# A change to a kernel

A Trainium2 kernel in Tile for eight cores. Each change is traced through the code before it is run; then its result is given, and at the end why.

## The inputs

From the reference program:

~~~python
kernel_name = 'mk_adj_ffn_d1_adj_r2_58db5b'
~~~

The reference program's inputs, by name, type and shape, before any split over the cores:

~~~text
x: bfloat16 [16, 512, 256]
adj: bfloat16 [16, 512, 512]
L0_gnn_W1: bfloat16 [512, 256]
L0_gnn_b1: bfloat16 [512]
L0_gnn_gamma: bfloat16 [512]
L0_gnn_beta: bfloat16 [512]
L0_gnn_W2: bfloat16 [256, 512]
L0_gnn_b2: bfloat16 [256]
L0_ffn_router_w: bfloat16 [256, 4]
L0_ffn_router_b: bfloat16 [4]
L0_ffn_expert_w: bfloat16 [4, 256, 256]
L0_ffn_expert_b: bfloat16 [4, 256]
L0_ffn_out_w: bfloat16 [256, 256]
L0_ffn_out_b: bfloat16 [256]
L0_ffn_norm_w: bfloat16 [256]
~~~

## The kernel

This version passes the check below.

~~~python
import concourse.bass as bass
import concourse.tile as tile
from concourse import mybir
from concourse.replica_groups import get_cc_xor_peer_info
F32 = mybir.dt.float32
BF = mybir.dt.bfloat16
ALU = mybir.AluOpType
ACT = mybir.ActivationFunctionType
AX = mybir.AxisListType
ALL = ("core_a", "core_b", "hbm")
def input_shard_spec():
    return {"x": (ALL, None, None), "adj": (ALL, None, None)}
def kernel(tc, ins, outs):
    nc = tc.nc
    out = outs[0]
    x, adj = ins["x"], ins["adj"]
    v, s, g, pe = nc.vector, nc.scalar, nc.gpsimd, nc.tensor
    with (
        tc.tile_pool(name="const", bufs=1) as cp,
        tc.tile_pool(name="work", bufs=2) as wp,
        tc.tile_pool(name="small", bufs=2) as sp,
        tc.tile_pool(name="unit", bufs=1) as up,
        tc.psum_pool(name="ps", bufs=4) as pp,
    ):
        ring = [0]
        def bank(shape, dt=F32):
            return pp.tile(shape, dt, tag=f"b{ring[0]}", name="b")
        xs, adjs = [], []
        for n in range(2):
            xs.append(cp.tile([128, 4, 256], BF, name=f"x{n}"))
            adjs.append(cp.tile([128, 4, 512], BF, name=f"adj{n}"))
        w1 = cp.tile([128, 4, 256], BF, name="w1")
        w2 = cp.tile([128, 2, 512], BF, name="w2")
        ew = cp.tile([128, 2, 4, 256], BF, name="ew")
        ow = cp.tile([128, 2, 256], BF, name="ow")
        rw = cp.tile([128, 2, 4], BF, name="rw")
        b1c = cp.tile([128, 4], BF, name="b1c")
        ew0 = cp.tile([128, 4, 256], BF, name="ew0")
        gam = cp.tile([128, 512], BF, name="gam")
        bet = cp.tile([128, 512], BF, name="bet")
        b2b = cp.tile([128, 256], BF, name="b2b")
        rbb = cp.tile([128, 4], BF, name="rbb")
        obb = cp.tile([128, 256], BF, name="obb")
        nwb = cp.tile([128, 256], BF, name="nwb")
        def row(name):
            t = ins[name]
            return t[:].rearrange("(o f) -> o f", o=1).partition_broadcast(128)
        s.preload_act_table_set("silu_and_others")
        warm = cp.tile([128, 512], BF, name="warm")
        v.memset(warm[:], 0.0)
        wps = bank([128, 512])
        for _ in range(11):
            pe.matmul(wps[:], lhsT=warm[:, 0:128], rhs=warm[:], start=True, stop=True)
        adj0 = adj[0].rearrange("(p j) d -> p j d", j=4)
        nc.sync.dma_start(out=xs[0][:], in_=x[0].rearrange("(p j) d -> p j d", j=4))
        for jj in range(2):
            nc.sync.dma_start(out=adjs[0][:, 2 * jj:2 * jj + 2, :], in_=adj0[:, 2 * jj:2 * jj + 2, :])
        nc.sync.dma_start(out=xs[1][:], in_=x[1].rearrange("(p j) d -> p j d", j=4))
        nc.sync.dma_start(out=adjs[1][:], in_=adj[1].rearrange("(p j) d -> p j d", j=4))
        nc.sync.dma_start(out=w1[:], in_=ins["L0_gnn_W1"][:, :].rearrange("(a p) d -> p a d", p=128))
        nc.sync.dma_start(out=w2[:], in_=ins["L0_gnn_W2"][:, :].rearrange("(a p) d -> p a d", p=128))
        nc.sync.dma_start(out=b1c[:], in_=ins["L0_gnn_b1"][:].rearrange("(a p) -> p a", p=128))
        nc.sync.dma_start(out=gam[:], in_=row("L0_gnn_gamma"))
        nc.sync.dma_start(out=bet[:], in_=row("L0_gnn_beta"))
        nc.sync.dma_start(out=b2b[:], in_=row("L0_gnn_b2"))
        rtw = ins["L0_ffn_router_w"]
        exw = ins["L0_ffn_expert_w"]
        nc.sync.dma_start(out=rw[:, 0, :], in_=rtw[0:128, :])
        nc.sync.dma_start(out=rw[0:127, 1, :], in_=rtw[129:256, :])
        nc.sync.dma_start(out=rw[127:128, 1, :], in_=ins["L0_ffn_router_b"][:].rearrange("(o e) -> o e", o=1))
        nc.sync.dma_start(out=rbb[:], in_=rtw[128:129, :].partition_broadcast(128))
        nc.sync.dma_start(out=ew[:, 0, :, :], in_=exw[:, 0:128, :].rearrange("e p h -> p e h"))
        nc.sync.dma_start(out=ew[0:127, 1, :, :], in_=exw[:, 129:256, :].rearrange("e p h -> p e h"))
        nc.sync.dma_start(out=ew[127:128, 1, :, :], in_=ins["L0_ffn_expert_b"][:, :].rearrange("(o e) h -> o e h", o=1))
        nc.sync.dma_start(out=ew0[:], in_=exw[:, 128:129, :].rearrange("e o h -> o e h").partition_broadcast(128))
        nc.sync.dma_start(out=ow[:], in_=ins["L0_ffn_out_w"][:, :].rearrange("(a p) h -> p a h", p=128))
        nc.sync.dma_start(out=obb[:], in_=row("L0_ffn_out_b"))
        nc.sync.dma_start(out=nwb[:], in_=row("L0_ffn_norm_w"))
        xfs = []
        for i in range(5):
            t = cp.tile([128, 2, 258], BF, name=f"xf_{i}")
            v.memset(t[:, :, 256:257], 1.0)
            xfs.append(t)
        ident = cp.tile([128, 128], BF, name="ident")
        g.memset(ident[:], 0.0)
        g.affine_select(
            out=ident[:], in_=ident[:], compare_op=ALU.not_equal, fill=1.0, base=0,
            pattern=[[-1, 128]], channel_multiplier=1,
        )
        onec = cp.tile([128, 1], BF, name="onec")
        v.memset(onec[:], 1.0)
        mhalf = cp.tile([128, 4], F32, name="mhalf")
        v.memset(mhalf[:], -0.5)
        thr = cp.tile([128, 4, 4], F32, name="thr")
        v.memset(thr[:], 0.0)
        for i in range(4):
            v.memset(thr[:, i, i:i + 1], 1.0)
            if i:
                v.memset(thr[:, i, 0:i], -1.2e-38)
        def rsqrt(dst, src, arg, eps, op0=ALU.max, eng=v):
            w = dst.shape[-1]
            t = sp.tile([128, w], F32, name=f"rsq_t{w}")
            eng.tensor_scalar(out=t[:], in0=src, scalar1=arg, scalar2=eps, op0=op0, op1=ALU.add)
            return lambda lo, hi: g.tensor_tensor(out=dst[:, lo:hi], in0=t[:, lo:hi], in1=mhalf[:, lo:hi], op=ALU.pow)
        st_ = [dict(), dict()]
        def on(n, f, *args):
            ring[0] = n
            return f(n, *args)
        def adj_h(n):
            hs = wp.tile([128, 4, 512], BF, name="hs")
            for j in range(4):
                v.tensor_scalar(out=hs[:, j, :], in0=adjs[n][:, j, :], scalar1=0.0, scalar2=None, op0=ALU.not_equal)
            ht = wp.tile([128, 4, 512], BF, name="ht")
            tps = []
            for kk in range(2):
                tp = bank([128, 2, 512], BF)
                for k2 in range(2):
                    k = 2 * kk + k2
                    for j in range(4):
                        pe.transpose(out=tp[:, k2, j * 128:(j + 1) * 128], in_=hs[:, j, k * 128:(k + 1) * 128],
                                     identity=ident[:])
                if kk == 0:
                    s.copy(out=ht[:, 0:2, :], in_=tp[:])
                tps.append(tp)
            cps = bank([128, 8])
            for k in range(4):
                for j in range(4):
                    pe.matmul(cps[:, k:k + 1], lhsT=hs[:, j, k * 128:(k + 1) * 128], rhs=onec[:],
                              start=(j == 0), stop=(j == 3))
                pe.matmul(cps[:, 4 + k:5 + k], lhsT=adjs[n][:, 0, k * 128:(k + 1) * 128], rhs=ident[:, 0:1],
                          start=True, stop=True)
            st_[n].update(hs=hs, ht=ht, cps=cps, tp=tps[1])
        def adj_t(n):
            ht, cps = st_[n]["ht"], st_[n]["cps"]
            be = sp.tile([128, 4], F32, name="be")
            wc = sp.tile([128, 4, 2], BF, name="wc")
            g.memset(wc[:], 1.0)
            v.tensor_copy(out=ht[:, 2:4, :], in_=st_[n]["tp"][:])
            v.tensor_copy(out=wc[:, :, 0], in_=cps[:, 4:8])
            v.tensor_scalar(out=be[:], in0=cps[:, 0:4], scalar1=1.0, scalar2=None, op0=ALU.max)
            v.reciprocal(out=be[:], in_=be[:])
            st_[n].update(be=be, wc=wc)
        def ln1_stats(n):
            st = sp.tile([128, 4, 6], F32, name="st_a")
            mv = sp.tile([128, 4, 2], F32, name="mv_a")
            rs = sp.tile([128, 4], F32, name="rs_a")
            for j in range(4):
                v.bn_stats(out=st[:, j, :], in_=xs[n][:, j, :])
            for j in range(4):
                v.bn_aggr(out=mv[:, j, :], in_=st[:, j, :])
            rsqrt(rs[:], mv[:, :, 1], 0.0, 1e-5)(0, 4)
            st_[n].update(mv=mv, rs=rs)
        def ln1_norm(n):
            mv, rs = st_[n]["mv"], st_[n]["rs"]
            xl = wp.tile([128, 4, 256], BF, name="xln")
            for j in range(4):
                v.tensor_scalar(
                    out=xl[:, j, :], in0=xs[n][:, j, :], scalar1=mv[:, j, 0:1], scalar2=rs[:, j:j + 1],
                    op0=ALU.subtract, op1=ALU.mult,
                )
            st_[n].update(xl=xl)
        def deg(n):
            ht, wc = st_[n]["ht"], st_[n]["wc"]
            dps = bank([128, 4, 2])
            for j in range(4):
                for k in range(4):
                    pe.matmul(dps[:, j, :], lhsT=ht[:, k, j * 128:(j + 1) * 128], rhs=wc[:, k, :],
                              start=(k == 0), stop=(k == 3))
            d0 = sp.tile([128, 4], F32, name="d0")
            v.tensor_scalar(out=d0[:], in0=dps[:, :, 0], scalar1=1.2e-38, scalar2=None, op0=ALU.max)
            v.reciprocal(out=d0[:], in_=d0[:])
            dnc = sp.tile([128, 4], F32, name="dnc")
            v.scalar_tensor_tensor(out=dnc[:], in0=dps[:, :, 0], scalar=0.0, in1=d0[:], op0=ALU.is_gt, op1=ALU.mult)
            dnh = sp.tile([128, 4], BF, name="dnh")
            v.tensor_copy(out=dnh[:], in_=dnc[:])
            kap = sp.tile([128, 4], F32, name="kap")
            v.tensor_tensor(out=kap[:], in0=dps[:, :, 1], in1=dnc[:], op=ALU.mult)
            dbp = bank([128, 512])
            for j in range(4):
                pe.matmul(dbp[:, j * 128:(j + 1) * 128], lhsT=dnh[:, j:j + 1].to_broadcast([128, 128]), rhs=ident[:],
                          start=True, stop=True)
            db = wp.tile([128, 512], BF, name="db")
            s.copy(out=db[:], in_=dbp[:])
            st_[n].update(dn=dnc, db=db, kap=kap)
        def xbias(n):
            xbt = wp.tile([128, 4, 256], BF, name="xb")
            for j in range(4):
                g.tensor_tensor(out=xbt[:, j, :], in0=xs[n][:, j, :], in1=b2b[:], op=ALU.add)
                g.tensor_tensor(out=xbt[:, j, :], in0=xbt[:, j, :], in1=st_[n]["xl"][:, j, :], op=ALU.add)
            st_[n].update(xb=xbt)
        def xbias2(n):
            xbt, kap = st_[n]["xb"], st_[n]["kap"]
            t = wp.tile([128, 4, 256], BF, name="kbw")
            for j in range(4):
                g.tensor_scalar(out=t[:, j, :], in0=bWb[:], scalar1=kap[:, j:j + 1], scalar2=None, op0=ALU.mult)
                g.tensor_tensor(out=xbt[:, j, :], in0=xbt[:, j, :], in1=t[:, j, :], op=ALU.add)
        def edges(n, src):
            hs, be = st_[n]["hs"], st_[n]["be"]
            ms = wp.tile([128, 4, 256], BF, name="ms")
            for kk in range(2):
                mp = bank([128, 2, 256])
                for k2 in range(2):
                    k = 2 * kk + k2
                    for j in range(4):
                        pe.matmul(mp[:, k2, :], lhsT=hs[:, j, k * 128:(k + 1) * 128], rhs=src[:, j, :],
                                  start=(j == 0), stop=(j == 3))
                for k2 in range(2):
                    k = 2 * kk + k2
                    s.activation(out=ms[:, k, :], in_=mp[:, k2, :], func=ACT.Copy, scale=be[:, k:k + 1])
            return ms
        w1t = cp.tile([128, 2, 512], BF, name="w1t")
        w2t = cp.tile([128, 4, 256], BF, name="w2t")
        bWb = cp.tile([128, 256], F32, name="bWb")
        def weights1():
            tp = bank([128, 2, 512], BF)
            for d in range(2):
                for a in range(4):
                    pe.transpose(out=tp[:, d, a * 128:(a + 1) * 128], in_=w1[:, a, d * 128:(d + 1) * 128],
                                 identity=ident[:])
            s.copy(out=w1t[:], in_=tp[:])
        def weights2():
            w2g = cp.tile([128, 2, 512], F32, name="w2g")
            w2b = cp.tile([128, 2, 512], BF, name="w2b")
            sm = cp.tile([128, 2], F32, name="w2sum")
            bw = cp.tile([128, 2], F32, name="w2bw")
            w2c = cp.tile([128, 2, 512], BF, name="w2c")
            r512 = 512.0 ** 0.5
            for a in range(2):
                v.scalar_tensor_tensor(out=w2g[:, a, :], in0=w2[:, a, :], scalar=r512, in1=gam[:], op0=ALU.mult,
                                       op1=ALU.mult, accum_out=sm[:, a:a + 1])
            on(0, conv1_nodes)
            for a in range(2):
                v.scalar_tensor_tensor(out=w2b[:, a, :], in0=w2[:, a, :], scalar=1.0, in1=bet[:], op0=ALU.mult,
                                       op1=ALU.mult, accum_out=bw[:, a:a + 1])
            v.tensor_scalar(out=sm[:], in0=sm[:], scalar1=1.0 / 512, scalar2=None, op0=ALU.mult)
            for a in range(2):
                v.tensor_scalar(out=w2c[:, a, :], in0=w2g[:, a, :], scalar1=sm[:, a:a + 1], scalar2=None,
                                op0=ALU.subtract)
            bwh = cp.tile([128, 2], BF, name="w2bwh")
            v.tensor_copy(out=bwh[:], in_=bw[:])
            st_[0].update(w2c=w2c, bwh=bwh)
        def weights3():
            w2c, bwh = st_[0]["w2c"], st_[0]["bwh"]
            tp2 = bank([128, 4, 256], BF)
            for h in range(4):
                for a in range(2):
                    pe.transpose(out=tp2[:, h, a * 128:(a + 1) * 128], in_=w2c[:, a, h * 128:(h + 1) * 128],
                                 identity=ident[:])
            s.copy(out=w2t[:], in_=tp2[:])
            bp = bank([128, 256])
            for a in range(2):
                pe.matmul(bp[:, a * 128:(a + 1) * 128], lhsT=bwh[:, a:a + 1].to_broadcast([128, 128]), rhs=ident[:],
                          start=True, stop=True)
            s.copy(out=bWb[:], in_=bp[:])
        def conv1_edges(n):
            st_[n].update(ms=edges(n, st_[n]["xl"]))
        def conv1_nodes(n):
            ht, ms = st_[n]["ht"], st_[n]["ms"]
            tt = wp.tile([128, 2, 512], BF, name="tt")
            for d in range(2):
                tps = bank([128, 512])
                for k in range(4):
                    pe.matmul(tps[:], lhsT=ms[:, k, d * 128:(d + 1) * 128], rhs=ht[:, k, :],
                              start=(k == 0), stop=(k == 3))
                v.tensor_tensor(out=tt[:, d, :], in0=tps[:], in1=st_[n]["db"][:], op=ALU.mult)
            st_[n].update(tt=tt)
        def hidden(n):
            tt = st_[n]["tt"]
            rt = wp.tile([128, 4, 512], BF, name="rt")
            sq = wp.tile([128, 4, 512], BF, name="sq")
            for h in range(4):
                zp = bank([128, 512])
                for d in range(2):
                    pe.matmul(zp[:], lhsT=w1t[:, d, h * 128:(h + 1) * 128], rhs=tt[:, d, :],
                              start=(d == 0), stop=(d == 1))
                s.activation(out=rt[:, h, :], in_=zp[:], func=ACT.Relu, bias=b1c[:, h:h + 1])
                v.tensor_tensor(out=sq[:, h, :], in0=rt[:, h, :], in1=rt[:, h, :], op=ALU.mult)
            stp = bank([128, 8])
            for j in range(4):
                for h in range(4):
                    pe.matmul(stp[:, j:j + 1], lhsT=rt[:, h, j * 128:(j + 1) * 128], rhs=onec[:],
                              start=(h == 0), stop=(h == 3))
            for j in range(4):
                for h in range(4):
                    pe.matmul(stp[:, 4 + j:5 + j], lhsT=sq[:, h, j * 128:(j + 1) * 128], rhs=onec[:],
                              start=(h == 0), stop=(h == 3))
            mu = sp.tile([128, 4], F32, name="mu")
            m2 = sp.tile([128, 4], F32, name="m2")
            v.tensor_copy(out=mu[:], in_=stp[:, 0:4])
            v.scalar_tensor_tensor(out=m2[:], in0=mu[:], scalar=-1.0 / 512, in1=mu[:], op0=ALU.mult, op1=ALU.mult)
            v.tensor_tensor(out=m2[:], in0=stp[:, 4:8], in1=m2[:], op=ALU.add)
            rs = sp.tile([128, 4], F32, name="rsg")
            powr = rsqrt(rs[:], m2[:], 0.0, 512e-5)
            powr(0, 2)
            powr(2, 4)
            y0 = wp.tile([128, 4, 256], BF, name="y0")
            for jj in range(2):
                yp = bank([128, 2, 256])
                for j2 in range(2):
                    j = 2 * jj + j2
                    for h in range(4):
                        pe.matmul(yp[:, j2, :], lhsT=rt[:, h, j * 128:(j + 1) * 128], rhs=w2t[:, h, :],
                                  start=(h == 0), stop=(h == 3))
                for j2 in range(2):
                    j = 2 * jj + j2
                    s.activation(out=y0[:, j, :], in_=yp[:, j2, :], func=ACT.Copy, scale=rs[:, j:j + 1])
            st_[n].update(y0=y0)
        def conv2(n):
            ht = st_[n]["ht"]
            ms = edges(n, st_[n]["y0"])
            x2 = []
            for jj in range(2):
                xj = wp.tile([128, 2, 256], BF, name=f"x2_{jj}")
                op_ = bank([128, 2, 256])
                for j2 in range(2):
                    j = 2 * jj + j2
                    for k in range(4):
                        pe.matmul(op_[:, j2, :], lhsT=ht[:, k, j * 128:(j + 1) * 128], rhs=ms[:, k, :],
                                  start=(k == 0), stop=(k == 3))
                for j2 in range(2):
                    j = 2 * jj + j2
                    v.scalar_tensor_tensor(out=xj[:, j2, :], in0=op_[:, j2, :], scalar=st_[n]["dn"][:, j:j + 1],
                                           in1=st_[n]["xb"][:, j, :], op0=ALU.mult, op1=ALU.add)
                x2.append(xj)
            st_[n].update(x2=x2)
        class Unit:
            def __init__(self, i, n, chunks, res, off):
                self.i, self.n, self.chunks, self.nj, self.res, self.off = i, n, chunks, len(chunks), res, off
                self.t = f"u{i}"
            def x2(self, j):
                c = self.chunks[j]
                return st_[self.n]["x2"][c // 2][:, c % 2, :]
        def route(n, u):
            nj, t = u.nj, u.t
            xf = xfs[u.i]
            u.xf = xf
            st = sp.tile([128, nj, 6], F32, name=f"st_b{t}")
            mv = sp.tile([128, nj, 2], F32, name=f"mv_b{t}")
            rs = sp.tile([128, nj], F32, name=f"rs_b{t}")
            for j in range(nj):
                v.bn_stats(out=st[:, j, :], in_=u.x2(j))
            for j in range(nj):
                v.bn_aggr(out=mv[:, j, :], in_=st[:, j, :])
            rsqrt(rs[:], mv[:, :, 1], 0.0, 1e-5)(0, nj)
            for j in range(nj):
                v.tensor_scalar(out=xf[:, j, 0:256], in0=u.x2(j), scalar1=mv[:, j, 0:1], scalar2=rs[:, j:j + 1],
                                op0=ALU.subtract, op1=ALU.mult)
            tp = bank([128, 2, nj * 128], BF)
            xt = up.tile([128, 2, nj * 128], BF, name=f"xt{t}")
            for j in range(nj):
                for d in range(2):
                    pe.transpose(out=tp[:, d, j * 128:(j + 1) * 128], in_=xf[:, j, d * 129:d * 129 + 128],
                                 identity=ident[:])
            s.copy(out=xt[:], in_=tp[:])
            u.xt = xt
            lp = bank([128, nj, 8])
            for j in range(nj):
                for d in range(2):
                    pe.matmul(lp[:, j, :], lhsT=xt[:, d, j * 128:(j + 1) * 128], rhs=rw2[:, d, :],
                              start=(d == 0), stop=(d == 1))
            L = sp.tile([128, nj, 4], F32, name=f"L{t}")
            llo = sp.tile([128, nj, 4], F32, name=f"llo{t}")
            v.tensor_copy(out=llo[:], in_=lp[:, :, 4:8])
            v.tensor_tensor(out=L[:], in0=lp[:, :, 0:4], in1=llo[:], op=ALU.add)
            D = sp.tile([128, nj, 4, 4], F32, name=f"D{t}")
            v.tensor_tensor(out=D[:], in0=L[:].unsqueeze(2).to_broadcast([128, nj, 4, 4]),
                            in1=L[:].unsqueeze(3).to_broadcast([128, nj, 4, 4]), op=ALU.subtract)
            v.tensor_tensor(out=D[:], in0=D[:], in1=thr[:].unsqueeze(1).to_broadcast([128, nj, 4, 4]), op=ALU.is_gt)
            rank = sp.tile([128, nj, 4], F32, name=f"rank{t}")
            v.tensor_reduce(out=rank[:], in_=D[:], axis=AX.X, op=ALU.add)
            sl = sp.tile([128, nj, 4], F32, name=f"sl{t}")
            v.scalar_tensor_tensor(out=sl[:], in0=rank[:], scalar=1.5, in1=L[:], op0=ALU.is_lt, op1=ALU.mult)
            S = sp.tile([128, nj], F32, name=f"S{t}")
            v.tensor_reduce(out=S[:], in_=sl[:], axis=AX.X, op=ALU.add)
            th = sp.tile([128, nj, 4], F32, name=f"th{t}")
            v.scalar_tensor_tensor(out=th[:], in0=S[:].unsqueeze(2).to_broadcast([128, nj, 4]), scalar=-0.5, in1=L[:],
                                   op0=ALU.mult, op1=ALU.add)
            sel = sp.tile([128, nj, 4], F32, name=f"sel{t}")
            v.tensor_scalar(out=sel[:], in0=rank[:], scalar1=1.5, scalar2=None, op0=ALU.is_lt)
            s.activation(out=th[:], in_=th[:], func=ACT.Tanh)
            mk = sp.tile([128, nj, 4], BF, name=f"mk{t}")
            v.scalar_tensor_tensor(out=mk[:], in0=th[:], scalar=1.0, in1=sel[:], op0=ALU.add, op1=ALU.mult)
            dg = up.tile([128, nj, 4, 128], BF, name=f"dg{t}")
            v.tensor_tensor(out=dg[:].rearrange("p j e c -> p (j e) c"),
                            in0=ident[:].unsqueeze(1).to_broadcast([128, 4 * nj, 128]),
                            in1=mk[:].rearrange("p j e -> p (j e)").unsqueeze(2).to_broadcast([128, 4 * nj, 128]),
                            op=ALU.mult)
            u.dg = dg
            xo = up.tile([128, nj, 256], BF, name=f"xo{t}")
            for j in range(nj):
                g.tensor_tensor(out=xo[:, j, :], in0=xf[:, j, 0:256], in1=obb[:], op=ALU.add)
            u.xo = xo
        def experts(n, u):
            nj, t, xt = u.nj, u.t, u.xt
            shs = []
            for j in range(nj):
                sh = up.tile([128, 4, 256], BF, name=f"sh{t}{j}")
                for ee in range(2):
                    ep = bank([128, 2, 256])
                    for d in range(2):
                        pe.matmul(ep[:], lhsT=xt[:, d, j * 128:(j + 1) * 128], rhs=ew[:, d, 2 * ee:2 * ee + 2, :],
                                  start=(d == 0), stop=(d == 1))
                    s.activation(out=sh[:, 2 * ee:2 * ee + 2, :], in_=ep[:], func=ACT.Silu)
                shs.append(sh)
            cbp = bank([128, 2, nj * 128])
            for j in range(nj):
                for hh in range(2):
                    for e in range(4):
                        pe.matmul(cbp[:, hh, j * 128:(j + 1) * 128], lhsT=shs[j][:, e, hh * 128:(hh + 1) * 128],
                                  rhs=u.dg[:, j, e, :], start=(e == 0), stop=(e == 3))
            cb = up.tile([128, 2, nj * 128], BF, name=f"cb{t}")
            s.activation(out=cb[:], in_=cbp[:], func=ACT.Copy, scale=0.5)
            fp = bank([128, nj, 256])
            pe.matmul(fp[:], lhsT=ident[:], rhs=u.xo[:], start=True, stop=False)
            for j in range(nj):
                for hh in range(2):
                    pe.matmul(fp[:, j, :], lhsT=cb[:, hh, j * 128:(j + 1) * 128], rhs=ow[:, hh, :],
                              start=False, stop=(hh == 1 and j == nj - 1))
            ys = up.tile([128, 256], BF, name=f"ys{t}")
            yn = up.tile([128, nj, 256], BF, name=f"yn{t}")
            ss = sp.tile([128, nj], F32, name=f"ss{t}")
            ri = sp.tile([128, nj], F32, name=f"ri{t}")
            for j in range(nj):
                s.activation(out=ys[:], in_=fp[:, j, :], func=ACT.Square, accum_out=ss[:, j:j + 1])
            rsqrt(ri[:], ss[:], 1.0 / 256, 1e-6, op0=ALU.mult, eng=g)(0, nj)
            for j in range(nj):
                v.scalar_tensor_tensor(out=yn[:, j, :], in0=fp[:, j, :], scalar=ri[:, j:j + 1], in1=nwb[:],
                                       op0=ALU.mult, op1=ALU.mult)
                v.tensor_tensor(out=u.res[:, u.off + j, :], in0=yn[:, j, :], in1=u.x2(j), op=ALU.add)
        rw2 = cp.tile([128, 2, 8], BF, name="rw2")
        def weights4():
            rwf = cp.tile([128, 2, 4], F32, name="rwf")
            g.tensor_copy(out=rwf[:], in_=rw[:])
            g.tensor_tensor(out=rwf[:, 0, :], in0=rwf[:, 0, :], in1=rbb[:], op=ALU.subtract)
            g.tensor_tensor(out=rwf[0:127, 1, :], in0=rwf[0:127, 1, :], in1=rbb[0:127, :], op=ALU.subtract)
            g.tensor_copy(out=rw2[:, :, 0:4], in_=rwf[:])
            g.tensor_tensor(out=rw2[:, :, 4:8], in0=rwf[:], in1=rw2[:, :, 0:4], op=ALU.subtract)
            for e in range(4):
                g.tensor_tensor(out=ew[:, 0, e, :], in0=ew[:, 0, e, :], in1=ew0[:, e, :], op=ALU.subtract)
                g.tensor_tensor(out=ew[0:127, 1, e, :], in0=ew[0:127, 1, e, :], in1=ew0[0:127, e, :], op=ALU.subtract)
        pieces = [(0, 0, 2), (0, 2, 2), (1, 0, 2), (1, 2, 1), (1, 3, 1)]
        ress = [cp.tile([128, k, 256], BF, name=f"res{i}") for i, (_, _, k) in enumerate(pieces)]
        recvs = [cp.tile([128, 7, k * 256], BF, name=f"recv{i}") for i, (_, _, k) in enumerate(pieces)]
        units = [Unit(i, n, range(c0, c0 + k), ress[i], 0) for i, (n, c0, k) in enumerate(pieces)]
        Pool, SP = mybir.EngineType.Pool, mybir.EngineType.SP
        with tc.collective(replica_groups=[list(range(8))], shared_outs=[r_[:] for r_ in recvs], sems=6) as cc:
            byrank = out[:, :, :].rearrange("(q n) (p j) d -> p n q (j d)", n=2, j=4)
            def send(i):
                n, c0, k = pieces[i]
                src = ress[i][:].rearrange("p j d -> p (j d)")
                cols = slice(256 * c0, 256 * (c0 + k))
                for arm in tc.SwitchCoreId([Pool, SP], n=512):
                    r = arm.logical % 8
                    if r == 0:
                        nc.sync.dma_start(out=byrank[:, n, 0, cols], in_=src)
                        inc = 0
                        for q in range(1, 8):
                            inc += get_cc_xor_peer_info(arm.logical % 128 + q, q, node_id_4=arm.node_id_4).peer_dma_mask.bit_count()
                        if i == 0:
                            cc.wait_entry_barrier(synchronizes=[r_[:] for r_ in recvs])
                        cc.wait_inc(cc.sems[i], inc, acquire=[recvs[i][:]])
                        nc.sync.dma_start(out=byrank[:, n, 1:8, cols], in_=recvs[i][:])
                    else:
                        info = get_cc_xor_peer_info(arm.logical % 128, r, node_id_4=arm.node_id_4)
                        cc.remote_dma(
                            recvs[i][:, r - 1, :], src, remote_sem=cc.sems[i],
                            pid=info.peer_pid, routing_id=info.peer_routing_id, dma_engine_mask=info.peer_dma_mask,
                            local_sem=cc.sems[5],
                        )
                        cc.wait_inc(cc.sems[5], info.peer_dma_mask.bit_count(), acquire_for_writing=[ress[i][:]],
                                    block_collective=(i == len(pieces) - 1))
            E = mybir.EngineType
            with tc.manual_schedule(engines={E.DVE, E.Pool}):
                on(0, ln1_stats)
                on(0, adj_h)
                on(0, ln1_norm)
                on(0, adj_t)
                on(1, ln1_stats)
                on(0, conv1_edges)
                on(1, adj_h)
                on(0, deg)
                ring[0] = 1
                weights1()
                on(1, ln1_norm)
                on(1, adj_t)
                weights2()
                on(1, conv1_edges)
                on(1, deg)
                on(1, conv1_nodes)
                on(0, xbias)
                on(1, xbias)
                weights4()
            ring[0] = 0
            weights3()
            on(0, xbias2)
            on(0, hidden)
            on(1, xbias2)
            on(1, hidden)
            on(0, conv2)
            on(1, conv2)
            on(0, route, units[0])
            on(0, route, units[1])
            on(1, route, units[2])
            on(0, experts, units[0])
            send(0)
            on(0, experts, units[1])
            send(1)
            on(1, route, units[3])
            on(1, route, units[4])
            on(1, experts, units[2])
            send(2)
            on(1, experts, units[3])
            send(3)
            on(1, experts, units[4])
            send(4)
~~~

## The check

Each version is built for the chip and then run in the instruction-level simulator with its race detector on. The run must end, and the outputs must be finite and agree with the reference within bounds. A version can fail by a data race, a semaphore race, a deadlock, NaN or inf, wrong values, a read of memory that it has not written, or a refusal by the build. The simulator fills memory that was never written with NaN and refuses most reads of bytes that still belong to an earlier tile. Tile gives a tile its slot at its first write; tiles of one tag take their slots in the order in which the code first writes them, while other ready work may be reordered; a deadlock over slots is found when the kernel is built. The race detector takes semaphore waits and drains, with what follows from them, as order. Queue order serves between TensorE's matmuls and transposes, except in the row-tile case below; on another engine it does not order a compute instruction's write after an earlier compute instruction's read, whatever the distance. It also counts as data races, when nothing orders them, two engines on one PSUM bank and 32-partition quadrant, reads included; two matmuls from different row tiles of one tiling mode into one bank and quadrant; and two Pool instructions in which different Q7 cores both read or both write the same 16 partitions, the cores being counted from each operand's start partition. A wait on an engine's compute instruction covers its earlier compute instructions. Most reads of SBUF or PSUM bytes last written under another tensor's name are refused, padding included.

## Change 1, to the kernel above

~~~diff
--- before.py
+++ after.py
@@ -192,8 +192,10 @@
             xbt, kap = st_[n]["xb"], st_[n]["kap"]
             t = wp.tile([128, 4, 256], BF, name="kbw")
             for j in range(4):
-                g.tensor_scalar(out=t[:, j, :], in0=bWb[:], scalar1=kap[:, j:j + 1], scalar2=None, op0=ALU.mult)
-                g.tensor_tensor(out=xbt[:, j, :], in0=xbt[:, j, :], in1=t[:, j, :], op=ALU.add)
+                s.activation(out=t[:, j, :], in_=bWb[:], func=ACT.Copy, scale=kap[:, j:j + 1])
+            with tc.issue_after(st_[n]["pow"]):
+                for j in range(4):
+                    g.tensor_tensor(out=xbt[:, j, :], in0=xbt[:, j, :], in1=t[:, j, :], op=ALU.add)
         def edges(n, src):
             hs, be = st_[n]["hs"], st_[n]["be"]
             ms = wp.tile([128, 4, 256], BF, name="ms")
@@ -229,9 +231,11 @@
                 v.scalar_tensor_tensor(out=w2g[:, a, :], in0=w2[:, a, :], scalar=r512, in1=gam[:], op0=ALU.mult,
                                        op1=ALU.mult, accum_out=sm[:, a:a + 1])
             on(0, conv1_nodes)
+            on(1, conv1_edges)
             for a in range(2):
                 v.scalar_tensor_tensor(out=w2b[:, a, :], in0=w2[:, a, :], scalar=1.0, in1=bet[:], op0=ALU.mult,
                                        op1=ALU.mult, accum_out=bw[:, a:a + 1])
+            on(1, deg)
             v.tensor_scalar(out=sm[:], in0=sm[:], scalar1=1.0 / 512, scalar2=None, op0=ALU.mult)
             for a in range(2):
                 v.tensor_scalar(out=w2c[:, a, :], in0=w2g[:, a, :], scalar1=sm[:, a:a + 1], scalar2=None,
@@ -275,6 +279,8 @@
                               start=(d == 0), stop=(d == 1))
                 s.activation(out=rt[:, h, :], in_=zp[:], func=ACT.Relu, bias=b1c[:, h:h + 1])
                 v.tensor_tensor(out=sq[:, h, :], in0=rt[:, h, :], in1=rt[:, h, :], op=ALU.mult)
+            if n == 0:
+                weights3()
             stp = bank([128, 8])
             for j in range(4):
                 for h in range(4):
@@ -284,15 +290,13 @@
                 for h in range(4):
                     pe.matmul(stp[:, 4 + j:5 + j], lhsT=sq[:, h, j * 128:(j + 1) * 128], rhs=onec[:],
                               start=(h == 0), stop=(h == 3))
-            mu = sp.tile([128, 4], F32, name="mu")
             m2 = sp.tile([128, 4], F32, name="m2")
-            v.tensor_copy(out=mu[:], in_=stp[:, 0:4])
-            v.scalar_tensor_tensor(out=m2[:], in0=mu[:], scalar=-1.0 / 512, in1=mu[:], op0=ALU.mult, op1=ALU.mult)
+            v.scalar_tensor_tensor(out=m2[:], in0=stp[:, 0:4], scalar=-1.0 / 512, in1=stp[:, 0:4], op0=ALU.mult, op1=ALU.mult)
             v.tensor_tensor(out=m2[:], in0=stp[:, 4:8], in1=m2[:], op=ALU.add)
             rs = sp.tile([128, 4], F32, name="rsg")
             powr = rsqrt(rs[:], m2[:], 0.0, 512e-5)
             powr(0, 2)
-            powr(2, 4)
+            st_[n]["pow"] = powr(2, 4).ins
             y0 = wp.tile([128, 4, 256], BF, name="y0")
             for jj in range(2):
                 yp = bank([128, 2, 256])
@@ -305,6 +309,7 @@
                     j = 2 * jj + j2
                     s.activation(out=y0[:, j, :], in_=yp[:, j2, :], func=ACT.Copy, scale=rs[:, j:j + 1])
             st_[n].update(y0=y0)
+            xbias2(n)
         def conv2(n):
             ht = st_[n]["ht"]
             ms = edges(n, st_[n]["y0"])
@@ -353,15 +358,14 @@
                                  identity=ident[:])
             s.copy(out=xt[:], in_=tp[:])
             u.xt = xt
-            lp = bank([128, nj, 8])
+            lp = bank([128, nj, 4])
             for j in range(nj):
                 for d in range(2):
-                    pe.matmul(lp[:, j, :], lhsT=xt[:, d, j * 128:(j + 1) * 128], rhs=rw2[:, d, :],
-                              start=(d == 0), stop=(d == 1))
+                    for hl in range(2):
+                        pe.matmul(lp[:, j, :], lhsT=xt[:, d, j * 128:(j + 1) * 128], rhs=rw2[:, d, 4 * hl:4 * hl + 4],
+                                  start=(d == 0 and hl == 0), stop=(d == 1 and hl == 1))
             L = sp.tile([128, nj, 4], F32, name=f"L{t}")
-            llo = sp.tile([128, nj, 4], F32, name=f"llo{t}")
-            v.tensor_copy(out=llo[:], in_=lp[:, :, 4:8])
-            v.tensor_tensor(out=L[:], in0=lp[:, :, 0:4], in1=llo[:], op=ALU.add)
+            v.tensor_copy(out=L[:], in_=lp[:])
             D = sp.tile([128, nj, 4, 4], F32, name=f"D{t}")
             v.tensor_tensor(out=D[:], in0=L[:].unsqueeze(2).to_broadcast([128, nj, 4, 4]),
                             in1=L[:].unsqueeze(3).to_broadcast([128, nj, 4, 4]), op=ALU.subtract)
@@ -381,7 +385,7 @@
             mk = sp.tile([128, nj, 4], BF, name=f"mk{t}")
             v.scalar_tensor_tensor(out=mk[:], in0=th[:], scalar=1.0, in1=sel[:], op0=ALU.add, op1=ALU.mult)
             dg = up.tile([128, nj, 4, 128], BF, name=f"dg{t}")
-            v.tensor_tensor(out=dg[:].rearrange("p j e c -> p (j e) c"),
+            (g if u.i in (1, 2) else v).tensor_tensor(out=dg[:].rearrange("p j e c -> p (j e) c"),
                             in0=ident[:].unsqueeze(1).to_broadcast([128, 4 * nj, 128]),
                             in1=mk[:].rearrange("p j e -> p (j e)").unsqueeze(2).to_broadcast([128, 4 * nj, 128]),
                             op=ALU.mult)
@@ -467,8 +471,9 @@
                             pid=info.peer_pid, routing_id=info.peer_routing_id, dma_engine_mask=info.peer_dma_mask,
                             local_sem=cc.sems[5],
                         )
-                        cc.wait_inc(cc.sems[5], info.peer_dma_mask.bit_count(), acquire_for_writing=[ress[i][:]],
-                                    block_collective=(i == len(pieces) - 1))
+                        if i == len(pieces) - 1:
+                            cc.wait_inc(cc.sems[5], len(pieces) * info.peer_dma_mask.bit_count(),
+                                        acquire_for_writing=[r_[:] for r_ in ress], block_collective=True)
             E = mybir.EngineType
             with tc.manual_schedule(engines={E.DVE, E.Pool}):
                 on(0, ln1_stats)
@@ -480,36 +485,33 @@
                 on(1, adj_h)
                 on(0, deg)
                 ring[0] = 1
+                wps = bank([128, 512])
+                for _ in range(2):
+                    pe.matmul(wps[:], lhsT=ident[:], rhs=st_[0]["ht"][:, 0, :], start=True, stop=True)
                 weights1()
                 on(1, ln1_norm)
                 on(1, adj_t)
                 weights2()
-                on(1, conv1_edges)
-                on(1, deg)
                 on(1, conv1_nodes)
                 on(0, xbias)
                 on(1, xbias)
                 weights4()
-            ring[0] = 0
-            weights3()
-            on(0, xbias2)
             on(0, hidden)
-            on(1, xbias2)
             on(1, hidden)
             on(0, conv2)
-            on(1, conv2)
             on(0, route, units[0])
             on(0, route, units[1])
-            on(1, route, units[2])
+            on(1, conv2)
             on(0, experts, units[0])
             send(0)
+            on(1, route, units[2])
             on(0, experts, units[1])
             send(1)
-            on(1, route, units[3])
-            on(1, route, units[4])
             on(1, experts, units[2])
             send(2)
-            on(1, experts, units[3])
+            on(0, route, units[3])
+            on(1, route, units[4])
+            on(0, experts, units[3])
             send(3)
             on(1, experts, units[4])
             send(4)
~~~

### Trace

1. The hunks, in the diff's order.
- `xbias2`: the product `kbw` moves from Pool to `s.activation(... ACT.Copy, scale=kap)`; the adds stay on Pool inside `tc.issue_after(st_[n]["pow"])`.
- `weights2`: gains `on(1, conv1_edges)` and `on(1, deg)`; the later calls go.
- `hidden`: calls `weights3()` when `n == 0`; drops `mu`; `m2` is computed straight from `stp`; stores `pow`; ends with `xbias2(n)`.
- `route`: `lp` is 4 columns wide with four accumulating matmuls per `j`; `llo` goes; `dg` of units 1 and 2 moves to Pool.
- `send`: one wait on `sems[5]` in the last send, for all five.
- Schedule: two dummy matmuls into a `b1` bank; `conv2(1)`, the routes and the ring numbers of unit 3 change.

2. `xbias2`. Are the new ScalarE operands legal and written? `bWb` is F32 `[128,256]` in SBUF, `kap[:, j:j+1]` is F32 `[128,1]`, and the output is BF in SBUF. The Trainium skill on ScalarE allows a per-partition pointer scale. `bWb` is written by `s.copy(out=bWb[:], in_=bp[:])` in `weights3`, which now runs inside `hidden(0)` before the first `xbias2(0)`. `kap` of n=0 comes from `on(0, deg)`, that of n=1 from `on(1, deg)` inside `weights2`. The adds read `t` across engines, a dependency Tile records. Closed.

3. `issue_after`. Is `pow` set before its use? `st_[n]["pow"] = powr(2, 4).ins` precedes `xbias2(n)` at the end of the same `hidden(n)`. `powr` is a lambda that returns the Pool `tensor_tensor` instruction, and the adds are on Pool too, so the edge is between same-engine instructions. Could it form a cycle? The `pow` needs `t` of `rsqrt`, which comes from `m2`, which comes from `stp`; none of these needs `xb`. No cycle.

4. `weights2`, under the manual DVE and Pool order. `conv1_edges(1)` needs `hs` from `adj_h(1)`, `xl` from `ln1_norm(1)` and `be` from `adj_t(1)`; all are called earlier. `deg(1)` needs `ht` and `wc`, complete after `adj_t(1)`. Its DVE instructions now stand before the scaling of `sm`, which nothing in `deg(1)` reads. `conv1_nodes(1)` follows `weights2`, with `ms`, `ht` and `db` ready. Closed.

5. Slots of `b1`. Order of first writes: two `tp` and `cps` of `adj_h(1)`, the new `wps` as fourth, then `tp` of `weights1` as fifth.
- The fifth needs a free slot: the first `tp` is freed by `s.copy(out=ht[:, 0:2, :]...)`.
- The two `mp` of `conv1_edges(1)` need two free slots; the second `tp` and `cps` are both freed by `adj_t(1)`, earlier on DVE.
- `dps` and `dbp` need free slots too: `wps` is freed when its matmuls end, `weights1`'s `tp` by the copy to `w1t`.

The dummy matmuls read `ident` and `ht[:, 0, :]`, written by that same kind of copy for n=0. No slot cycle and no unwritten read.

6. Slots of `b0` in `hidden(0)`. Four `zp` banks, then `tp2` and `bp` from `weights3`, then `stp`, then two `yp`. Each `zp` is freed by its Relu, `tp2` and `bp` by `s.copy`. `w2t` is written before the `yp` matmuls read it. `w2c` and `bwh` were stored by `weights2`. Closed.

7. `m2`. The new line:
`v.scalar_tensor_tensor(out=m2[:], in0=stp[:, 0:4], scalar=-1.0 / 512, in1=stp[:, 0:4], op0=ALU.mult, op1=ALU.mult)`.
`stp = bank([128, 8])` is a PSUM tile, so `in0` and `in1` are both PSUM tensor inputs. Does the engine take two? The Trainium skill's page on PSUM says a VectorE instruction may take at most one tensor input from PSUM; with two, the second reads as zeros and no error is reported. Its exceptions are pointer scalars and the `MATCH_VALUE_LOAD` pairs; `in1` is neither. That both name the same bytes makes no exception there.
The removed `v.tensor_copy(out=mu[:], in_=stp[:, 0:4])` supplied both operands from SBUF.

8. What follows in numbers. Intended: `m2 = Σr² − (Σr)²/512`, 512 times the variance. With `in1` zero the first instruction gives 0, and the next gives `m2 = Σr²`. `rt` is a Relu output, so its mean is positive. For roughly Gaussian inputs of unit spread, the mean square is 0.5 and the variance about 0.34. `rs` then falls by sqrt(0.34/0.5), about 0.82. `y0` is scaled by `rs`, so the second convolution's contribution is about 18 % small on every row, finite throughout. It enters `x2`, the router logits and the residual.
Does anything cancel it? `w2c` only removes the mean from the weights, and `r512` is a constant. Nothing downstream restores the factor: the norm in `route` acts on the sum of the branch and `xb`. The fault stands.

9. `lp`. Four matmuls per `j`: `start` only at d=0, hl=0, `stop` only at d=1, hl=1. For j=0 the group ends before j=1 starts; j=1's `start` clears the bank's bits but not j=0's data, and j=0 gets no further add. The columns `rw2[:, d, 0:4]` and `4:8` are the high and low parts, so the sum equals the old `L`. The copy has one PSUM input. Closed.

10. `dg` on Pool. `ident`, `mk` and `dg` are all SBUF tiles from partition 0, so each Q7 core keeps its own 16 partitions. `th` and `sel` feed `mk` on DVE, a tracked dependency. Legal.

11. `sems[5]`. Each of the five sends adds `bit_count()` of the same mask for a given peer. The single wait is `len(pieces) * bit_count()`, the full total, which no subset can meet. Each `ress[i]` is written by its own unit only, so the dropped waits for writing guarded no later write. `sems[i]` for receiving is unchanged. Closed.

12. Schedule. `route` and `experts` use `n` only through the ring; `u.x2` uses `self.n`, so `on(0, route, units[3])` still reads `st_[1]`. `conv2(1)` precedes `route` of units 2, 3 and 4. `x2_0` and `x2_1` have two slots for the two graphs. Closed.

13. Weighing. Slots, semaphores and new readers close. The one fault is step 7: two PSUM inputs in one VectorE instruction, met on every schedule in both `hidden` calls. By the skill it raises no error and drops the squared-mean term, so finite wrong values are the forecast. An outright refusal of the operand pair by the build is the second possibility, which the printed lines do not show.

Verdict before the run: it gives wrong values (chance of passing: 14 in 100).

### Result

The version was refused by the build.

~~~text
AssertionError: scalar_tensor_tensor: in0 and in1 cannot both be in PSUM; an instruction reads at most one non-scalar input from PSUM (copy one to SBUF first)
~~~

## Trying a fix

Step 7 found this fault. The message's `in0` and `in1` are the two `stp[:, 0:4]` operands of the `m2` `scalar_tensor_tensor` in `hidden`, both PSUM. The build refuses the pair before any values exist. The square's operands must come from SBUF again.

~~~diff
--- before.py
+++ after.py
@@ -292,5 +292,7 @@
                               start=(h == 0), stop=(h == 3))
             m2 = sp.tile([128, 4], F32, name="m2")
-            v.scalar_tensor_tensor(out=m2[:], in0=stp[:, 0:4], scalar=-1.0 / 512, in1=stp[:, 0:4], op0=ALU.mult, op1=ALU.mult)
+            mu = sp.tile([128, 4], F32, name="mu")
+            v.tensor_copy(out=mu[:], in_=stp[:, 0:4])
+            v.scalar_tensor_tensor(out=m2[:], in0=mu[:], scalar=-1.0 / 512, in1=mu[:], op0=ALU.mult, op1=ALU.mult)
             v.tensor_tensor(out=m2[:], in0=stp[:, 4:8], in1=m2[:], op=ALU.add)
             rs = sp.tile([128, 4], F32, name="rsg")
~~~

The copy reads one PSUM input, the square reads `mu` twice from SBUF, and the add after it has only `stp[:, 4:8]` in PSUM. `mu` is F32 with two slots for two graphs, as in the passing kernel. The refusal stopped the build in `hidden(0)`, so it may hide a fault behind it: `.ins` with `issue_after`, the single `sems[5]` wait, or `dg` on Pool. The trace closes these, so a pass is likelier. Chance of passing: 80 in 100.

The patched version passed the check.

The run confirms that the operand pair was the fault: the patched version, not run on a chip, passes. The patch cures the fault and gives up the removal of the `mu` copy, one VectorE copy in each `hidden` call. "The square's operands must come from SBUF again" is too strong: one of the two in SBUF is enough. The other hunks passed together; none was tested alone.

## Why change 1 failed

A VectorE instruction may take at most one tensor input from PSUM, as the Trainium skill's PSUM page states, and the builder asserts it when the instruction is made; an immediate scalar does not count. Before the change, `v.tensor_copy(out=mu[:], in_=stp[:, 0:4])` was the only read of those sums from the bank, and the square took both inputs from SBUF.

On a chip. The build refuses this version, so no program exists and nothing reaches a chip.

The trace in hindsight. Step 7 found the right line and the right rule. Step 13 went wrong after it: it ranked "finite wrong values" above a refusal, on the strength of step 8, which had worked out "`rs` then falls by sqrt(0.34/0.5), about 0.82". What was assumed without checking is that an operand pair the skill describes as raising no error on the chip would also get through the builder. The check's own text lists "a refusal by the build" among the failures, and `stp = bank([128, 8])` is visibly a PSUM tile when the instruction is built. A static limit of this kind can be tested at that call, before any value exists, so the arithmetic of step 8 describes a program that was never made. The patched version keeps the parts of the change that steps 3, 10 and 11 closed.

To carry over. When a change lets a two-input VectorE instruction read PSUM, for example by removing a copy out of the bank, count its non-scalar PSUM inputs: two, even of the same bytes, are refused by the build.
